# A change to a kernel

A Trainium2 kernel in raw Bass. Each change is traced through the code before it is run; then its result is given, and at the end why.

## The inputs

From the reference program:

~~~python
kernel_name = 'mk_gnn_preln_d4_gnn_r32_41b06c'
~~~

The reference program's inputs, by name, type and shape:

~~~text
x: float32 [3125, 96]
src: int32 [103125]
dst: int32 [103125]
edge_attr_64: float32 [103125, 64]
edge_weight: float32 [103125]
L1_gnn_W_e: float32 [256, 96]
L1_gnn_b_e: float32 [96]
L1_gnn_W_n: float32 [256, 96]
L1_gnn_b_n: float32 [96]
L2_gnn_W1: float32 [96, 96]
L2_gnn_b1: float32 [96]
L2_gnn_W2: float32 [96, 96]
L2_gnn_b2: float32 [96]
L2_gnn_gn1_w: float32 [96]
L2_gnn_gn1_b: float32 [96]
L2_gnn_gn1_a: float32 [96]
L2_gnn_gn2_w: float32 [96]
L2_gnn_gn2_b: float32 [96]
L2_gnn_gn2_a: float32 [96]
L3_gnn_W1: float32 [96, 96]
L3_gnn_b1: float32 [96]
L3_gnn_W2: float32 [96, 96]
L3_gnn_b2: float32 [96]
~~~

## The kernel

This version passes the check below. Parts that the changes do not touch are left out, as marked.

~~~python
from contextlib import ExitStack
import concourse.bass as bass
from concourse import mybir
F32, F16, BF16 = mybir.dt.float32, mybir.dt.float16, mybir.dt.bfloat16
I32, I16 = mybir.dt.int32, mybir.dt.int16
ALU = mybir.AluOpType
ACT = mybir.ActivationFunctionType
AX = mybir.AxisListType
P = 128
N, D, E, DE = 3125, 96, 103125, 64
NT = -(-N // P)
NP = NT * P
LAST = N - (NT - 1) * P
ET = 896
EG = ET // P
WIN = 8
NW = NP // WIN
WPT = P // WIN
WC = WIN * NT
CH = 4
FEW = CH - 1
GW = 4
NG = NW // GW
GT = 2 * (GW - 1) + CH
FRONT = 2 * (GW - 1)
SWB = 4
WSLOT = (0, 1, 2, 0, 1, 2, 0, 1)
SE = 6
NS = 135
LONG = 4
NL = -(-NS // LONG)
TS = NS * SE
TAIL = -(-E // P) - (NS - 1) * SE
QW = 32
NO_NODE = 4000
H0 = 450
TCLAMP = -(-E // P)
ETC = TCLAMP + 16
ETB = TCLAMP + CH
ETK = FRONT + TCLAMP + GT + 2
NOCOL = -1.0
BIAS, MANTISSA = 127, 23
WTOP = 14
TINY = 1e-30
# ... lines 45 to 49 left out
RING = 5
EVAC0 = 7
TG = ((0, 7), (7, 13), (13, 19), (19, 25))
LOSCALE = 2048.0
HSCALE = 4096.0
NORM_MAX, LN_MAX = 56.0, 9.75
FIRST = 6
AB = 6
SQ = 3
# ... lines 59 to 62 left out
    def sb(self, name, shape, dt):
        return self.ctx.enter_context(self.nc.sbuf_tensor(f"{self.stage}_{name}", shape, dt))
    def ps(self, name, shape, dt=F32):
        return self.ctx.enter_context(self.nc.psum_tensor(f"{self.stage}_{name}", shape, dt))
    def sem(self, name):
        return self.ctx.enter_context(self.nc.semaphore(f"{self.stage}_{name}"))
class Chain:
    def __init__(self, eng, sem):
        self.eng, self.sem, self.n = eng, sem, 0
# ... lines 72 to 77 left out
        self.eng, self.sem, self.n = eng, sem, 0
# ... lines 79 to 92 left out
        most = m.sb("most", [P, EG], F32)
        rowno = m.sb("rowno", [P, P], F32)
        colno = m.sb("colno", [P, P], F32)
        ident = m.sb("ident", [P, P], F32)
        ones = m.sb("ones", [P, P], F32)
        spread = m.sb("spread", [P, 2, EG, P], F32)
        up = m.sb("up", [P, ET], F32)
        down = m.sb("down", [P, ET], F32)
        low = m.sb("low", [P, GW], F32)
        high = m.sb("high", [P, GW], F32)
# ... lines 103 to 106 left out
        pair = CT[:, 0:2, :].rearrange("p t d -> p (t d)")[:, 0:6 * ETK].rearrange("p (a t z) -> p a t z", a=3, z=2)
        rest = CT[:, 3, 0:2 * ETK].bitcast(F32)
        largest = m.sb("largest", [P, 1], F32)
        largest_row = m.sb("largest_row", [1, 1], F32)
        bits = m.sb("bits", [P, 1], I32)
        scale = m.sb("scale", [P, 1], I32)
# ... lines 113 to 118 left out
        base = m.sb("base", [P, NS], F32)
# ... lines 120 to 123 left out
        wide = m.ps("wide", [P, 2 * P])
# ... lines 125 to 133 left out
        s_big = m.sem("largest_weights_found")
        s_wide = m.sem("largest_weight_spread")
# ... lines 136 to 276 left out
def build_matrices(nc, tab_d, pair_d, key, smod, weight, CT, indeg, spare, later, C_d, W_d):
    NCOL = 3
    HALF = WC // 2
    with ExitStack() as ctx:
# ... lines 281 to 285 left out
        ident = m.sb("ident", [P, P], F16)
# ... lines 287 to 291 left out
        CW = NP // 2
        Wtwo = [words[:, CW + 2 * WC * r:CW + 2 * WC * (r + 1)] for r in range(2)] + [m.sb("Wtwo", [P, 2 * WC], F32)[:, :]]
        M = [words[:, 0:CW].bitcast(F16).rearrange("p (c i a z) -> p c i a z", c=CH, i=GW, z=2),
             m.sb("M", [P, CH, GW, HALF, 2], F16)]
        S = m.sb("S", [P, 2, PARTS, GT, P // 2, 2], F16)
# ... lines 297 to 303 left out
        win = m.ps("win", [P, 4, 512])
        tp = m.ps("tp", [P, 4, 8, P], F16)
# ... lines 306 to 314 left out
        s_evac = m.sem("window_out")
# ... lines 316 to 323 left out
        def group_range(eng, regs, g):
            eng.load(regs, tab[0:1, bass.ds(g, 1), :])
            why = "edge_ranges clamps the tables"
            first = nc.s_assert_within(eng.snap(regs[0]), 0, FRONT + TCLAMP, skip_runtime_bounds_check_because=why)
# ... lines 328 to 330 left out
        def window_range(eng, regs, g, i):
# ... lines 332 to 334 left out
            first = nc.s_assert_within(eng.snap(regs[0]), 0, FRONT + TCLAMP, skip_runtime_bounds_check_because=why)
            end = nc.s_assert_within(eng.snap(regs[1]), 1, FRONT + TCLAMP + 1, skip_runtime_bounds_check_because=why)
# ... lines 337 to 414 left out
        def _(dve):
            dve.wait_ge(s_const, 5)
            nc.vector.tensor_tensor(ident[:, :], rowh, colsS[:, :, :].rearrange("p a b -> p (a b)"), ALU.is_equal).then_inc(s_ready, 1)
# ... lines 418 to 425 left out
            def sources(b, r, turn):
                dve.wait_ge(s_sw[r], turn * 16 + 16)
                nc.vector.tensor_tensor(S[:, b, 0, :, :, :], colsS[:, :, :].unsqueeze(1).to_broadcast(TILE),
                                        sw[:, r, 0, :, :].unsqueeze(2).to_broadcast(TILE), ALU.is_equal).then_inc(s_hot, 1)
# ... lines 430 to 438 left out
            def one_more(b, i, t):
# ... lines 440 to 443 left out
                nc.vector.tensor_tensor(kx[:, :], key[:, bass.ds(t, 1)], base, ALU.subtract).then_inc(s_xstep, 1)
                nc.vector.tensor_copy(wx[:, 0:1], weight[:, bass.ds(t, 1)]).then_inc(s_xstep, 1)
                nc.vector.tensor_tensor(Sx[:, 0, :], colsS[:, :, :].rearrange("p a b -> p (a b)"),
                                        smod[:, bass.ds(t, 1)].to_broadcast([P, P]), ALU.is_equal).then_inc(s_xstep, 1)
                dve.wait_ge(s_xstep, n + 3)
                nc.vector.tensor_tensor(Mx[:, :], colsM[:, :, :].rearrange("p a b -> p (a b)"),
                                        kx[:, :].to_broadcast([P, WC]), ALU.is_equal).then_inc(s_xstep, 1)
                nc.vector.tensor_tensor(restx[:, 0:1], weight[:, bass.ds(t, 1)], wx[:, 0:1], ALU.subtract).then_inc(s_xstep, 1)
# ... lines 452 to 454 left out
                nc.vector.tensor_tensor(Sx[:, 1:PARTS, :], Sx[:, 0, :].unsqueeze(1).to_broadcast([P, PARTS - 1, P]),
                                        wx[:, :].unsqueeze(2).to_broadcast([P, PARTS - 1, P]), ALU.mult).then_inc(s_xmade, 1)
            def group(b, r, g, turn):
# ... lines 458 to 467 left out
                with dve.If(past > 1):
                    with dve.Fori(0, GW) as i:
                        first, end = window_range(dve, regs, g, i)
# ... lines 471 to 478 left out
        def _(pe):
            pe.sem_inc(s_built, 2 * GW)
            pe.sem_inc(s_xused, 1)
            pe.sem_inc(s_evac, EVAC0)
# ... lines 483 to 493 left out
            def products(b, i, tiles):
                for u in tiles:
                    for part in range(PARTS):
                        out = win[:, i, 0:WC] if part == 0 else win[:, i, WC:2 * WC]
                        mm = pe.matmul(out, S[:, b, part, 2 * i + u, :, :].rearrange("p a z -> p (a z)"),
# ... lines 499 to 502 left out
            def more_products(i):
                for part in range(PARTS):
                    out = win[:, i, 0:WC] if part == 0 else win[:, i, WC:2 * WC]
                    mm = pe.matmul(out, Sx[:, part, :], Mx[:, :], start=False, stop=False, skip_group_check=True)
                return mm
            def turn(j, b, g):
                first, end = TG[g]
                pe.wait_ge(s_ct, j * len(TG) + g + 1)
                if g == 0:
                    pe.wait_ge(s_evac, j * (2 * WPT) + 2 * WPT + EVAC0 - 1)
                for k in range(first, end):
                    mm = pe.transpose(tp[:, g, k - first, :],
                                      Cblk[:, b, k, :] if isinstance(b, int) else
                                      Cblk[:, bass.ds(b, 1), k, :].rearrange("p o d -> p (o d)"), ident[:, :])
                mm.then_inc(s_tp, 1)
            def node_tile(j, before, old):
                for q in range(WPT // GW):
# ... lines 520 to 522 left out
                    for i in range(GW):
                        w = g * GW + i
                        pe.wait_ge(s_evac, 2 * w + 1)
# ... lines 526 to 528 left out
                        with pe.If(past > 1):
                            first, ends = group_range(pe, regs, g)
                            with pe.If(ends[i] > first + (2 * i + CH)):
                                with pe.Fori(first + (2 * i + CH), ends[i], 1):
# ... lines 533 to 536 left out
                        if before is not None and i == 1:
                            turn(before, old, q)
            node_tile(0, None, 0)
            with pe.Fori(0, NT // 2) as pair:
                with pe.Fori(0, 2) as old:
                    node_tile(pair * 2 + old + 1, pair * 2 + old, old)
            for g in range(len(TG)):
                turn(NT - 1, 0, g)
        @block.scalar
        def _(act):
            act.preload_act_table(ACT.Copy)
            def turned(j, g):
                first, end = TG[g]
                act.wait_ge(s_tp, j * len(TG) + g + 1)
                nc.scalar.activation(CT[:, bass.ds(j, 1), first * P:end * P],
                                     tp[:, g, 0:end - first, :].rearrange("p k d -> p (k d)").unsqueeze(1), ACT.Copy,
                                     accum_out=indeg[:, bass.ds(j * len(TG) + g, 1)]).then_inc(s_ct, 1)
            def node_tile(j, b, before):
                act.wait_ge(s_cst[b], (j - b) * 8 + 1)
                for u in range(WPT):
                    act.wait_ge(s_built, j * WPT + u + 1 + 2 * GW)
                    nc.scalar.activation(Cblk[:, b, :, u * WIN:(u + 1) * WIN],
                                         win[:, u % 4, 0:WC].rearrange("p (d k) -> p k d", d=WIN),
                                         ACT.Copy, scale=0.5).then_inc(s_evac, 1)
# ... lines 561 to 567 stand in the diff
            node_tile(0, 0, False)
            with act.Fori(0, NT // 2) as pair:
                node_tile(pair * 2 + 1, 1, True)
                node_tile(pair * 2 + 2, 0, True)
            for g in range(len(TG)):
                turned(NT - 1, g)
def layernorm_relu(nc, do, act_do, x, out, stat, scratch, eps=LN_EPS):
    mean, var, rstd = stat[:, 0, :], stat[:, 1, :], stat[:, 2, :]
    do(nc.vector.tensor_reduce(mean, x, AX.X, ALU.add))
    do(nc.vector.tensor_scalar(mean, mean, 1.0 / D, None, ALU.mult))
    do(nc.vector.tensor_tensor(out, x, mean.unsqueeze(2).to_broadcast([P, NT, D]), ALU.subtract))
    do(nc.vector.tensor_tensor(scratch, out, out, ALU.mult))
    do(nc.vector.tensor_reduce(var, scratch, AX.X, ALU.add))
    do(nc.vector.tensor_scalar(var, var, 1.0 / D, eps, ALU.mult, ALU.add))
    act_do()
    do(nc.vector.reciprocal(rstd, rstd))
    do(nc.vector.scalar_tensor_tensor(out, out, 0.0, rstd.unsqueeze(2).to_broadcast([P, NT, D]), ALU.max, ALU.mult))
def propagate(nc, x_in, x, CT, indeg, src_cols, We, be, Wn, bn, ident, first, P_d, Q_d):
    D2 = 2 * D
    LAST_STEP = (K_STEPS - 1) * NT
    TURN, PROD = 7, 8
    STEPS = NT + PROD
    with ExitStack() as ctx:
# ... lines 591 to 593 left out
        pairs = m.sb("U", [P, 2, NT, D2 + 2], F16)
        U = pairs[:, :, :, 0:D2].rearrange("p b k (a f) -> p b k a f", a=2)
        stat = m.sb("stat", [P, 3, NT], F32)
# ... lines 597 to 605 left out
        bias = m.sb("bias", [P, D2], F32)
# ... lines 607 to 612 left out
        acc = m.ps("acc", [P, RING, 512])
        tp = m.ps("tp", [P, 512])
# ... lines 615 to 621 left out
        s_c = m.sem("iotas_made")
        s_h = m.sem("h_made")
        s_tp = m.sem("h_turned")
        s_hT = m.sem("turned_h_out")
        s_pr = m.sem("term_products_done")
# ... lines 627 to 629 left out
        s_var = m.sem("root_wanted")
        s_root = m.sem("root_made")
        s_u = m.sem("part_pairs_made")
        s_acc = m.sem("products_done")
# ... lines 634 to 641 left out
        def _(sp):
# ... lines 643 to 645 left out
            for i, (w, b) in enumerate(((We, be), (Wn, bn))):
                sp.dma_start(Wt[:, 0, i * D:(i + 1) * D], w[0:D, :]).then_inc(s_w, 16)
                sp.dma_start(Wt[:, 1, i * D:(i + 1) * D], w[D:2 * D, :]).then_inc(s_w, 16)
                sp.dma_start(bias[:, i * D:(i + 1) * D],
                             b.rearrange("(o f) -> o f", o=1).to_broadcast([P, D])).then_inc(s_w, 16)
            sp.dma_start(first[:, :], src_cols[:, 0:SE]).then_inc(s_w, 16)
# ... lines 652 to 662 left out
        def _(pool):
            small = dict(allow_small_or_imprecise_dtypes=True)
            nc.gpsimd.iota(ident[:, :], pattern=[[1, P]], base=0, channel_multiplier=0, **small).then_inc(s_c, 1)
            nc.gpsimd.iota(rowno[:, :], pattern=[[0, 1]], base=0, channel_multiplier=1, **small).then_inc(s_c, 1)
        @block.vector
        def _(dve):
            did = Count(dve, s_v)
            def do(ins):
                did.after(did.put(ins))
            def centre(q):
# ... lines 673 to 676 left out
                nc.vector.tensor_tensor(h[:, t, :], x[:, t, :], mean[:, t].unsqueeze(2).to_broadcast([P, 5, D]),
                                        ALU.subtract).then_inc(s_xc, 1)
            def variance(q):
# ... lines 680 to 682 left out
                nc.vector.tensor_scalar(var[:, t], var[:, t], 1.0 / D, LN_EPS, ALU.mult, ALU.add).then_inc(s_var, 1)
            def first_values(q):
                t = slice(5 * q, 5 * q + 5)
                dve.wait_ge(s_root, q + 2)
# ... lines 687 to 690 left out
            def first_rests(q):
                t = slice(5 * q, 5 * q + 5)
                dve.wait_ge(s_hi, q + 1)
                nc.vector.tensor_tensor(h[:, t, :], h[:, t, :], U[:, 0, t, 0, :], ALU.subtract).then_inc(s_d, 1)
            nc.vector.memset(pairs[:, 0, :, D2:D2 + 1], 1.0)
            do(nc.vector.tensor_reduce(dc[:, :], indeg[:, :].rearrange("p (j g) -> p j g", g=len(TG)), AX.X, ALU.add))
            nc.vector.tensor_scalar(dc[:, :], dc[:, :], 2.0, 1.0, ALU.mult, ALU.max).then_inc(s_var, 1)
            centre(0)
            dve.wait_ge(s_root, 1)
# ... lines 700 to 712 left out
            dve.wait_ge(s_c, 2)
            do(nc.vector.tensor_scalar(ident[:, :], ident[:, :], rowno[:, :], None, ALU.is_equal))
            def whole(k, n):
                dve.wait_ge(s_lo, n + k + 1 + RING)
                nc.vector.tensor_tensor(s[:, k % RING, :], lo[:, k % RING, :], acc[:, k % RING, 0:D], ALU.add).then_inc(s_s, 1)
# ... lines 718 to 787 left out
        def _(act):
# ... lines 789 to 818 left out
            def low(k, n):
                act.wait_ge(s_acc, n + k + 1)
                if n == 0:
                    nc.scalar.activation(dr[:, k:k + 1], acc[:, k % RING, D2:D2 + 1], ACT.Sqrt, scale=2.0)
                nc.scalar.activation(lo[:, k % RING, :], acc[:, k % RING, D:2 * D], ACT.Copy,
                                     scale=1.0 / LOSCALE).then_inc(s_lo, 1)
# ... lines 825 to 846 left out
            def step(nxt, n):
                for k in range(NT + 1):
# ... lines 849 to 852 left out
                    if k >= 1:
                        act.wait_ge(s_d, n + k + 5)
                        nc.scalar.activation(U[:, nxt, k - 1, 1, :], d[:, (k - 1) % RING, :], ACT.Copy,
                                             scale=LOSCALE).then_inc(s_u, 1)
# ... lines 857 to 862 left out
        def _(pe):
# ... lines 864 to 868 left out
            def node_tile(cur, k, n):
                pe.wait_ge(s_lo, n + k + 1)
                pe.wait_ge(s_s, n + k + 1)
                for t in range(NT):
                    if k == 0:
                        pe.wait_ge(s_u, n + t + 1)
                    mm = product(cur, k, t, D2 + 1 if n == 0 else D2)
                mm.then_inc(s_acc, 1)
            def first_step():
# ... lines 878 to 883 left out
                for k in range(RING):
                    for t in range(20, NT):
                        mm = product(0, k, t, D2 + 1)
# ... lines 887 to 918 left out
def gated_edges(nc, src_cols, dst_cols, w_cols, attr, We, Wn, tabs_d, base_d, row_d, P_d, Q_d, ident, first_srcs, x, wdeg):
    D2 = 2 * D
    DK = DE + QW
    DG = D + 2
    with ExitStack() as ctx:
# ... lines 924 to 931 left out
        base = m.sb("base", [P, NS], F32)
# ... lines 933 to 949 left out
        G = m.sb("G", [P, 2, SE, DG], F32)
        zp = [m.ps(f"zp{h}", [P, SE, 256]) for h in range(2)]
        turn = [zp[h][:, :, :].rearrange("p (b u) f -> p b (u f)", u=2) for h in range(2)]
        sums_of = m.ps("acc", [P, 512])
        acc = [sums_of[:, h * QW:(h + 1) * QW] for h in range(2)]
# ... lines 955 to 959 left out
        s_c = m.sem("iotas_made")
# ... lines 961 to 964 left out
        s_hT = m.sem("turned_onehots_made")
# ... lines 966 to 974 left out
        s_acc = m.sem("sums_accumulated")
# ... lines 976 to 984 left out
        s_turn = m.sem("sums_turned")
# ... lines 986 to 1248 left out
        def _(pe):
# ... lines 1250 to 1324 left out
            for k in range(NT):
                q = k // 5
                mm = pe.transpose(turn[q // 3][:, q % 3, k % 5 * DG:(k % 5 + 1) * DG], aggT[:, k * P:(k + 1) * P],
# ... lines 1328 to 1330 left out
def turn_plan():
    slots, turned, out = {}, 0, 0
    for n in range(FIRST, NT):
        for half in range(2):
            ready = 0 if n == FIRST and half == 0 else max(FIRST - 1, n - 2 + half)
            outs = [out] if out < turned and (n, half) != (FIRST + 1, 0) else []
            turn = turned if turned <= ready else None
# ... lines 1338 to 1341 left out
def residual_gcn(nc, x, ident, C_d, layers):
    slots, last = turn_plan()
    halves = (range(0, NT // 2), range(NT // 2, NT))
    with ExitStack() as ctx:
# ... lines 1346 to 1350 left out
        U = m.sb("U", [P, NT, 2, D], F16)
        ones = m.sb("ones", [P, P], F32)
# ... lines 1353 to 1357 left out
        up = m.sb("up", [P, D], I32)
        down = m.sb("down", [P, D], I32)
        stat = m.sb("stat", [P, 3, NT], F32)
# ... lines 1361 to 1365 left out
        bound, more, bits = off, sq_off, var.bitcast(I32)
        acc = m.ps("acc", [P, FIRST, 512])
        tp = m.ps("tp", [P, 512])
        pr = m.ps("pr", [P, 512])
        first_mean, tot = pr[:, D:2 * D], acc[:, 1, 0:2 * D]
        NL = len(layers)
# ... lines 1372 to 1378 left out
        s_var = m.sem("root_wanted")
        s_root = m.sem("root_made")
        s_h = m.sem("h_made")
        s_hi = m.sem("high_parts_made")
        s_U = m.sem("part_pairs_made")
        s_acc = m.sem("aggregates_done")
# ... lines 1385 to 1387 left out
        s_hT = m.sem("turned_out")
        s_pr = m.sem("products_done")
# ... lines 1390 to 1396 left out
        def piece(q):
            return slice(5 * q, 5 * q + 5)
# ... lines 1399 to 1423 left out
        def _(dve):
            did = Count(dve, s_v)
            mean_x, var_x, rstd = stat[:, 0, :], stat[:, 1, :], stat[:, 2, :]
            def wide(v, n=5):
# ... lines 1428 to 1448 left out
            def low(i, q):
                t = piece(q)
                dve.wait_ge(s_hi, 5 * i + q + 1)
                nc.vector.tensor_tensor(U[:, t, 1, :], h[:, t, :], U[:, t, 0, :], ALU.subtract).then_inc(s_U, 1)
# ... lines 1453 to 1561 left out
        def _(act):
            act.preload_act_table(ACT.Sqrt)
            def squared(q):
                act.wait_ge(s_xc, q + 1)
                nc.scalar.activation(cv[:, piece(q), :], h[:, piece(q), :], ACT.Square).then_inc(s_xq, 1)
            def root(q):
                act.wait_ge(s_var, q + 1)
                nc.scalar.sqrt(stat[:, 2, piece(q)], stat[:, 1, piece(q)]).then_inc(s_root, 1)
            def high(i, q):
                act.wait_ge(s_h, 5 * i + q + 1)
                nc.scalar.activation(U[:, piece(q), 0, :], h[:, piece(q), :], ACT.Copy).then_inc(s_hi, 1)
            def lows(i, n):
                act.wait_ge(s_acc, i * NT + n + 1)
                if n >= AB:
                    act.wait_ge(s_tp, i * NT + n - AB + 1)
                nc.scalar.activation(agg[:, n % AB, :], acc[:, n % FIRST, D:2 * D], ACT.Copy).then_inc(s_lo, 1)
            def turned(i, n):
                act.wait_ge(s_tp, i * NT + n + 1)
                if n >= 2:
                    act.wait_ge(s_pr, i * NT + n - 1)
                nc.scalar.activation(hT[:, n % 2, :], tp[0:D, 0:P], ACT.Copy).then_inc(s_hT, 1)
# ... lines 1583 to 1598 left out
            for i in range(NL):
# ... lines 1600 to 1615 left out
                act.wait_ge(s_var, 5 + i + 1)
                nc.scalar.sqrt(sd, var).then_inc(s_root, 1)
# ... lines 1618 to 1621 left out
        def _(pe):
# ... lines 1623 to 1625 left out
            def turn(i, n):
                pe.wait_ge(s_agg, i * NT + n + 1)
                if n >= 1:
                    pe.wait_ge(s_hT, i * NT + n)
                pe.transpose(tp[0:D, 0:P], agg[:, n % AB, :], ident[:, :]).then_inc(s_tp, 1)
            def weigh(i, n):
                pe.wait_ge(s_hT, i * NT + n + 1)
# ... lines 1633 to 1636 left out
                pe.matmul(pr[:, 0:D], hT[:, n % 2, :], W[:, i, :], start=True, stop=True).then_inc(s_pr, 1)
            pe.wait_ge(s_C[0], 16 * FIRST)
            for i in range(NL):
                for q in range(4):
                    pe.wait_ge(s_U, 5 * i + q + 1)
# ... lines 1642 to 1644 left out
                pe.wait_ge(s_U, 5 * i + 5)
                for j in range(FIRST):
                    for k in range(20, NT):
                        mm = product(j, k)
                    mm.then_inc(s_acc, 1)
                for n in range(FIRST, NT):
                    for half in range(2):
                        outs, t = slots[n, half]
                        if n == FIRST + 1 and half == 0:
                            pe.wait_ge(s_cv, i * NT + 1)
                            pe.matmul(first_mean, ones[:, :], cv[:, 0, :], start=True, stop=True).then_inc(s_mid, 1)
                        for out in outs:
                            weigh(i, out)
                        if t is not None:
                            turn(i, t)
                        if half == 0:
                            if i == 0:
                                for q, (first, end) in enumerate(CG):
                                    if n == first:
                                        pe.wait_ge(s_C[q], 16 * (end - first))
                            pe.wait_ge(s_agg, i * NT + n - FIRST + 1)
                        for k in halves[half]:
                            mm = product(n, k)
                    mm.then_inc(s_acc, 1)
                for t in range(last, NT - 1):
                    weigh(i, t)
                turn(i, NT - 1)
                weigh(i, NT - 1)
                pe.wait_ge(s_sum, (i + 1) * (NT - 3))
                pe.matmul(tot, ones[:, :], total[:, :, :].rearrange("p a f -> p (a f)"), start=True, stop=False,
                          skip_group_check=True)
                for n, rows in ((NT - 2, P), (NT - 1, LAST)):
                    pe.wait_ge(s_cv, i * NT + n + 1)
                    pe.matmul(tot[:, 0:D], ones[0:rows, :], cv[0:rows, n, :], start=False, stop=(n == NT - 1),
                              skip_group_check=True)
                    pe.wait_ge(s_sq, i * NT + n + 1)
                    mm = pe.matmul(tot[:, D:2 * D], ones[0:rows, :], sq[0:rows, n % SQ, :], start=False, stop=(n == NT - 1),
                                   skip_group_check=True)
                mm.then_inc(s_tot, 1)
def stream_plan(orders, slots):
    holder, last, uses, loads = [None] * slots, [None] * slots, [], []
    for u, j in enumerate(j for order in orders for j in order):
        hit = j in holder
        if not hit:
            s = holder.index(None) if None in holder else min(range(slots), key=lambda q: last[q])
            loads.append((j, s, last[s]))
            holder[s] = j
        s = holder.index(j)
        last[s] = u
# ... lines 1694 to 1712 stand in the diff
        bias = m.sb("bias", [P, 2, D], F32)
        stat = m.sb("stat", [P, 3, NT], F32)
# ... lines 1715 to 1737 stand in the diff
        s_e = m.sem("exponentials_made")
        s_st = m.sem("out_stored")
        s_fin = m.sem("out_made")
        block = ctx.enter_context(nc.Block())
        GROUPS = NT // 5
        landed, seen = [], {}
# ... lines 1744 to 1749 stand in the diff
        def _(sp):
            for i, (w, b) in enumerate(layers):
                sp.dma_start(W[:, i, :], w).then_inc(s_par, 16)
                sp.dma_start(bias[:, i, :], b.rearrange("(o f) -> o f", o=1).to_broadcast([P, D])).then_inc(s_par, 16)
# ... lines 1754 to 1761 stand in the diff
                             x[:, group(g), :]).then_inc(s_st, 16)
            sp.wait_ge(s_st, 16 * GROUPS)
        @block.gpsimd
        def _(pool):
            nc.gpsimd.iota(colno[:, :], pattern=[[1, P]], base=0, channel_multiplier=0,
# ... lines 1767 to 1772 stand in the diff
            def root(n):
                def wait():
                    dve.sem_inc(s_var, 1)
                    dve.wait_ge(s_root, n)
                return wait
            def log_softmax(g):
                t = group(g)
                top, tot = stat[:, 0, t], stat[:, 1, t]
                do(nc.vector.tensor_reduce(top, h[:, t, :], AX.X, ALU.max))
                do(nc.vector.tensor_tensor(h[:, t, :], h[:, t, :], top.unsqueeze(2).to_broadcast([P, 5, D]), ALU.subtract))
                dve.sem_inc(s_exp, 1)
                do(nc.vector.tensor_tensor(x[:, t, :], x[:, t, :], h[:, t, :], ALU.add))
                dve.wait_ge(s_e, 2 * g + 1)
                do(nc.vector.tensor_reduce(tot, ex[:, :, :], AX.X, ALU.add))
                dve.sem_inc(s_exp, 1)
# ... lines 1788 to 1885 stand in the diff
                        nc.scalar.activation(ex[:, :, :], h[:, group(g), :], ACT.Exp).then_inc(s_e, 1)
                        act.wait_ge(s_exp, 2 * g + 2)
                        nc.scalar.activation(stat[:, 2, group(g)], stat[:, 1, group(g)], ACT.Ln).then_inc(s_e, 1)
# ... lines 1889 to 1924 stand in the diff
                    if i == 0 and n >= TURN + 1:
                        product(1, n - TURN - 1)
                if i == 0:
                    for k in range(NT - TURN, NT + 1):
# ... lines 1929 to 1934 stand in the diff
    pair_d = nc.dram_tensor("edge_pairs", [P, PARTS, 2 * ETK], F16, kind="Internal").ap()
    tabs_d = nc.dram_tensor("step_table", [1, NL, 2 * LONG], I16, kind="Internal").ap()
    base_d = nc.dram_tensor("step_bases", [P, NS], F32, kind="Internal").ap()
    Q_d = nc.dram_tensor("target_terms", [NP, 2 * D], F32, kind="Internal").ap()
    C_d = nc.dram_tensor("C_blocks", [NT, P, NP], F16, kind="Internal").ap()
    W_d = nc.dram_tensor("W_blocks", [NT, P, NP], F32, kind="Internal").ap()
    row_d = nc.dram_tensor("target_rows", [1, ET * P], I16, kind="Internal").ap()
    P_d = nc.dram_tensor("source_terms", [NP, 2 * D], F32, kind="Internal").ap()
    with ExitStack() as outer:
        o = Scope(nc, outer, "nodes")
        xs = o.sb("x", [P, NT, D], F32)
        ident = o.sb("ident", [P, P], F32)
        first = o.sb("first_sources", [P, SE], I32)
        unscale = o.sb("unscale", [P, 1], F32)
        with ExitStack() as inner:
            g = Scope(nc, inner, "graph")
            indeg = g.sb("indeg", [P, NT * len(TG)], F32)
            CT = g.sb("CT", [P, NT, NP], F16)
            with ExitStack() as ctx:
# ... lines 1954 to 1957 left out
                edge_ranges(nc, src_cols, dst_cols, dst_rows, w_cols, tab_d, tabs_d, base_d, row_d, pair_d, key, smod, weight, unscale, CT)
                build_matrices(nc, tab_d, pair_d, key, smod, weight, CT, indeg, xs, ident, C_d, W_d)
            propagate(nc, x, xs, CT, indeg, src_cols, We, be, Wn, bn, ident, first, P_d, Q_d)
        wdeg = o.sb("wdeg", [P, NT], F32)
        gated_edges(nc, src_cols, dst_cols, w_cols, attr, We, Wn, tabs_d, base_d, row_d, P_d, Q_d, ident, first, xs, wdeg)
        residual_gcn(nc, xs, ident, C_d, ((W1, b1, g1w, g1b, g1a), (W2, b2, g2w, g2b, g2a)))
        weighted_gcn(nc, xs, W_d, wdeg, unscale, ((V1, c1), (V2, c2)), out)
# ... lines 1965 to 2000 left out
~~~

## The check

Each version is built for the chip and then run in the instruction-level simulator with its race detector on. The run must end, and the outputs must be finite and agree with the reference within bounds. A version can fail by a data race, a semaphore race, a deadlock, NaN or inf, wrong values, a read of memory that it has not written, or a refusal by the build. The simulator fills memory that was never written with NaN and refuses most reads of bytes that still belong to an earlier tile.

## Change 1, to the kernel above

~~~diff
--- before.py
+++ after.py
@@ -561,7 +561,9 @@
                     r, done = WSLOT[u // 2], WSLOT[:u // 2].count(WSLOT[u // 2])
                     if u % 2 == 0:
                         act.wait_ge(s_wst[r], j * (16 * WSLOT.count(r)) + 16 * done + 1)
-                    nc.scalar.activation(Wtwo[r][:, u % 2 * WC:(u % 2 + 1) * WC], win[:, u % 4, WC:2 * WC], ACT.Copy).then_inc(s_evac, 1)
+                    nc.scalar.activation(Wtwo[r].rearrange("p (k w d) -> p w k d", w=2, d=WIN)[:, u % 2, :, :],
+                                         win[:, u % 4, WC:2 * WC].rearrange("p (d k) -> p k d", d=WIN),
+                                         ACT.Copy).then_inc(s_evac, 1)
                     if before and u % GW == 2:
                         turned(j - 1, u // GW)
             act.wait_ge(s_ready, 2)
@@ -1694,19 +1696,29 @@
         uses.append((j, s, not hit))
     return uses, loads
 def weighted_gcn(nc, x, W_d, wdeg, unscale, layers, out):
-    RW = 9
+    RW = 8
     RT = 3
-    KA = 16
+    KD = 16
     TURN = 2
     NL = len(layers)
     orders = (list(range(NT)), list(range(NT))[::-1])
     uses, loads = stream_plan(orders, RW)
     with ExitStack() as ctx:
         m = Scope(nc, ctx, "layer3")
-        ring = m.sb("ring", [P, RW, P, NT], F32)
-        turn = m.sb("turn", [P, RT, NT, P], F32)
+        ring = m.sb("ring", [P, RW, WPT // 2, NT, 2 * WIN], F32)
+        turn = m.sb("turn", [P, RT, NT, 2, P], F16)
         h = m.sb("h", [P, NT, D], F32)
         V = m.sb("V", [P, NL, NT, D], F32)
+        U = m.sb("U", [P, NT, 2, D], F16)
+        ones = m.sb("ones", [1, P], F32)
+        scaled_W = m.sb("scaled_W", [P, NT - KD, P], F32)
+        most = m.sb("most", [P, 6], F32)
+        row = m.sb("row", [1, 1], F32)
+        bits = m.sb("bits", [P, 1], I32)
+        up = m.sb("up", [P, NL + 1], I32)
+        down = m.sb("down", [P, NL + 1], I32)
+        scale = m.sb("scale", [P, 1], F32)
+        back = m.sb("back", [P, NL], F32)
         ident = m.sb("ident", [P, P], F32)
         colno = m.sb("colno", [P, P], F32)
         W = m.sb("W", [D, 2, D], F32)
@@ -1715,23 +1727,24 @@
         dinv = m.sb("dinv", [P, NT], F32)
         pos = m.sb("pos", [P, NT], F32)
         hT = m.sb("hT", [D, 2, P], F32)
-        part = m.sb("part", [P, 2, D], F32)
+        part = m.sb("part", [P, 2, 2, D], F32)
         ex = m.sb("ex", [P, 5, D], F32)
         tp = m.ps("tp", [P, 4, 512])
         acc = m.ps("acc", [P, 4, 512])
         s_par = m.sem("parameters_loaded")
         s_W = [m.sem(f"W_slot{s}_loaded") for s in range(RW)]
-        s_turn = m.sem("W_by_source_tile_first")
-        s_turn2 = m.sem("W_by_source_tile_rest")
+        s_turn = m.sem("W_high_parts")
+        s_low = m.sem("W_low_parts_first")
+        s_low2 = m.sem("W_low_parts_rest")
         s_c = m.sem("iotas_made")
         s_v = m.sem("dve_chain")
         s_var = m.sem("root_wanted")
         s_root = m.sem("root_made")
-        s_h = m.sem("h_made")
+        s_big = m.sem("bounds_wanted_and_h_made")
         s_tp = m.sem("h_turned")
-        s_hT = m.sem("turned_h_out")
-        s_pr = m.sem("hV_done")
-        s_V = m.sem("scaled_made")
+        s_hT = m.sem("turned_h_and_high_parts_out")
+        s_pr = m.sem("hV_and_bounds_done")
+        s_V = m.sem("scaled_and_part_pairs_made")
         s_acc = m.sem("aggregates_done")
         s_o = m.sem("conv_tiles_made")
         s_exp = m.sem("exponentials_wanted")
@@ -1744,6 +1757,17 @@
         for j, s, load in uses:
             seen[s] = seen.get(s, 0) + 16 * load
             landed.append(seen[s])
+        wide, spread = tp[0:1, 3, 256:256 + P], tp[:, 3, 256 + P:257 + P]
+        def by_tile(s, k):
+            return ring[:, s, :, k, :].rearrange("p v k d -> p k v d")
+        def two(u, part, k):
+            return turn[:, u % RT, k, part, :].rearrange("p k (v d) -> p k v d", d=2 * WIN)
+        def pair(u, part, k, v):
+            return turn[:, u % RT, k, part, v * 2 * WIN:(v + 1) * 2 * WIN]
+        def low_made(eng, u):
+            eng.wait_ge(s_low2, 6 * min(u + 1, RT) + 2 * max(0, u + 1 - RT))
+            if u >= RT:
+                eng.wait_ge(s_low, u - RT + 1)
         def group(g):
             return slice(NT - 5 * (g + 1), NT - 5 * g)
         @block.sync
@@ -1754,8 +1778,8 @@
             for j, s, freed in loads:
                 if freed is not None:
                     sp.wait_ge(s_turn, freed + 1)
-                    sp.wait_ge(s_turn2, freed + 1)
-                sp.dma_start(ring[:, s, :, :].rearrange("p d k -> p (d k)"), W_d[j, :, :]).then_inc(s_W[s], 16)
+                    low_made(sp, freed)
+                sp.dma_start(ring[:, s, :, :, :].rearrange("p v k d -> p (v k d)"), W_d[j, :, :]).then_inc(s_W[s], 16)
             for g in range(GROUPS):
                 sp.wait_ge(s_fin, g + 1)
                 sp.dma_start(out.rearrange("(k p) f -> p k f", p=P)[:, group(g), :],
@@ -1767,6 +1791,23 @@
                            allow_small_or_imprecise_dtypes=True).then_inc(s_c, 1)
             nc.gpsimd.iota(ident[:, :], pattern=[[0, P]], base=0, channel_multiplier=1,
                            allow_small_or_imprecise_dtypes=True).then_inc(s_c, 1)
+            nc.gpsimd.memset(ones[:, :], 1.0).then_inc(s_c, 1)
+            made = 0
+            for u, (j, s, load) in enumerate(uses):
+                pool.wait_ge(s_turn, u + 1)
+                for first in ((0, KD - 8, KD) if u < RT else (KD,)):
+                    end = NT if first == KD else first + 8
+                    k = slice(first, end)
+                    if made:
+                        pool.wait_ge(s_low2, made)
+                    nc.gpsimd.tensor_tensor(scaled_W[:, 0:end - first, :].rearrange("p k (v d) -> p k v d", d=2 * WIN),
+                                            by_tile(s, k),
+                                            scale[:, :].unsqueeze(2).unsqueeze(3).to_broadcast([P, end - first, WPT // 2, 2 * WIN]),
+                                            ALU.mult).then_inc(s_low2, 1)
+                    made += 2
+                    pool.wait_ge(s_low2, made - 1)
+                    nc.gpsimd.tensor_tensor(turn[:, u % RT, k, 1, :], scaled_W[:, 0:end - first, :], turn[:, u % RT, k, 0, :],
+                                            ALU.subtract).then_inc(s_low2, 1)
         @block.vector
         def _(dve):
             do = Chain(dve, s_v)
@@ -1788,98 +1829,137 @@
                 dve.wait_ge(s_e, 2 * g + 2)
                 nc.vector.tensor_tensor(x[:, t, :], x[:, t, :], stat[:, 2, t].unsqueeze(2).to_broadcast([P, 5, D]),
                                         ALU.subtract).then_inc(s_fin, 1)
-            def by_source(u):
+            def low(u):
                 j, s, load = uses[u]
-                if load:
-                    dve.wait_ge(s_W[s], landed[u])
-                if u >= RT:
-                    dve.wait_ge(s_acc, u - RT + 1)
-                nc.vector.tensor_copy(turn[:, u % RT, KA:, :],
-                                      ring[:, s, :, KA:].rearrange("p d k -> p k d")).then_inc(s_turn2, 1)
-            def piece(u, k):
-                j, s, load = uses[u]
-                if k == KA:
-                    dve.wait_ge(s_W[s], landed[u])
-                one = nc.vector.tensor_copy(turn[:, u % RT, k, :], ring[:, s, :, k])
-                if k == NT - 1:
-                    one.then_inc(s_turn2, 1)
-            dve.wait_ge(s_c, 2)
+                k = slice(0, KD)
+                dve.wait_ge(s_turn, u + 1)
+                for v in range(WPT // 2):
+                    one = nc.vector.scalar_tensor_tensor(pair(u, 1, k, v), ring[:, s, v, k, :], scale[:, :], pair(u, 0, k, v),
+                                                         ALU.mult, ALU.subtract)
+                one.then_inc(s_low, 1)
+            def largest(n):
+                do(nc.vector.tensor_reduce(most[:, 5:6], wdeg[:, :] if n == 0 else most[:, 0:5], AX.X, ALU.max,
+                                           apply_absolute_value=True))
+                dve.sem_inc(s_big, 1)
+            def largest_row(n):
+                dve.wait_ge(s_pr, n * (NT + 2) + 1)
+                do(nc.vector.tensor_reduce(row[:, :], wide, AX.X, ALU.max))
+                dve.sem_inc(s_big, 1)
+            def powers(n):
+                dve.wait_ge(s_pr, n * (NT + 2) + 2)
+                do(nc.vector.tensor_scalar(most[:, 5:6], spread, TINY, None, ALU.max))
+                do(nc.vector.tensor_scalar(bits[:, :], most[:, 5:6].bitcast(I32), MANTISSA, None, ALU.logical_shift_right))
+                do(nc.vector.tensor_scalar(up[:, n:n + 1], bits[:, :], -1.0, float(2 * BIAS + WTOP), ALU.mult, ALU.add))
+                do(nc.vector.tensor_scalar(up[:, n:n + 1], up[:, n:n + 1], MANTISSA, None, ALU.logical_shift_left))
+                do(nc.vector.tensor_scalar(bits[:, :], bits[:, :], float(-WTOP), None, ALU.add))
+                do(nc.vector.tensor_scalar(down[:, n:n + 1], bits[:, :], MANTISSA, None, ALU.logical_shift_left))
+                if n == 0:
+                    do(nc.vector.tensor_tensor(scale[:, :], unscale[:, :], up[:, 0:1].bitcast(F32), ALU.mult))
+                dve.sem_inc(s_big, 1)
+                if n > 0:
+                    do(nc.vector.tensor_tensor(back[:, n - 1:n], down[:, 0:1].bitcast(F32), down[:, n:n + 1].bitcast(F32),
+                                               ALU.mult))
+            def reach(i, q):
+                t = slice(5 * q, 5 * q + 5)
+                dve.wait_ge(s_V, i * (NT + 5) + 5 * q + 5)
+                do(nc.vector.tensor_reduce(most[:, q:q + 1], V[:, i, t, :].rearrange("p t f -> p (t f)"), AX.X, ALU.max,
+                                           apply_absolute_value=True))
+            def rests(i):
+                largest(i + 1)
+                largest_row(i + 1)
+                powers(i + 1)
+                for q in range(5):
+                    t = slice(5 * q, 5 * q + 5)
+                    dve.wait_ge(s_hT, (i + 1) * NT + 5 * i + q + 1)
+                    nc.vector.scalar_tensor_tensor(U[:, t, 1, :], V[:, i, t, :], up[:, i + 1:i + 2].bitcast(F32), U[:, t, 0, :],
+                                                   ALU.mult, ALU.subtract).then_inc(s_V, 1)
+            dve.wait_ge(s_c, 3)
             do(nc.vector.tensor_tensor(ident[:, :], ident[:, :], colno[:, :], ALU.is_equal))
+            largest(0)
             do(nc.vector.tensor_scalar(dinv[:, :], wdeg[:, :], 1.0, None, ALU.add))
             do(nc.vector.tensor_scalar(pos[:, :], dinv[:, :], 0.0, None, ALU.is_gt))
             do(nc.vector.tensor_scalar(dinv[:, :], dinv[:, :], 1e-30, None, ALU.max))
+            largest_row(0)
             root(1)()
             do(nc.vector.reciprocal(dinv[:, :], dinv[:, :]))
             do(nc.vector.tensor_tensor(dinv[:, :], dinv[:, :], pos[:, :], ALU.mult))
+            powers(0)
             layernorm_relu(nc, do, root(2), x[:, :, :], h[:, :, :], stat, V[:, 0, :, :])
             def scaled(i, k):
-                dve.wait_ge(s_pr, i * NT + k + 1)
+                dve.wait_ge(s_pr, i * NT + 2 * i + k + 3)
                 nc.vector.tensor_scalar(V[:, i, k, :], tp[:, k % 4, P:P + D], dinv[:, k:k + 1], None,
                                         ALU.mult).then_inc(s_V, 1)
             dve.wait_ge(s_par, 16 * 2 * NL)
-            dve.sem_inc(s_h, 1)
+            dve.sem_inc(s_big, 1)
             for k in range(NT):
                 scaled(0, k)
-                if k >= KA:
-                    piece(0, k)
-            for u in range(1, RT):
-                by_source(u)
+                if k % 5 == 4 and k > 4:
+                    reach(0, k // 5 - 1)
+            reach(0, 4)
+            rests(0)
             for i in range(NL):
                 base = i * NT
                 for n, j in enumerate(orders[i]):
                     dve.wait_ge(s_acc, base + n + 1)
-                    if base + n + RT < NL * NT:
-                        by_source(base + n + RT)
-                    if n == 0:
-                        dve.wait_ge(s_V, base + NT)
-                    do(nc.vector.scalar_tensor_tensor(part[:, n % 2, :], acc[:, n % 4, 0:D], unscale[:, :], V[:, i, j, :],
-                                                      ALU.mult, ALU.add))
-                    nc.vector.scalar_tensor_tensor(h[:, j, :], part[:, n % 2, :], dinv[:, j:j + 1], bias[:, i, :],
+                    do(nc.vector.scalar_tensor_tensor(part[:, n % 2, 0, :], acc[:, n % 4, D:2 * D], back[:, i:i + 1],
+                                                      V[:, i, j, :], ALU.mult, ALU.add))
+                    do(nc.vector.scalar_tensor_tensor(part[:, n % 2, 1, :], acc[:, n % 4, 0:D], back[:, i:i + 1],
+                                                      part[:, n % 2, 0, :], ALU.mult, ALU.add))
+                    nc.vector.scalar_tensor_tensor(h[:, j, :], part[:, n % 2, 1, :], dinv[:, j:j + 1], bias[:, i, :],
                                                    ALU.mult, ALU.add).then_inc(s_o, 1)
                     if i == 0 and n >= TURN + 1:
                         scaled(1, n - TURN - 1)
+                        if (n - TURN - 1) % 5 == 4 and n - TURN - 1 > 4:
+                            reach(1, (n - TURN - 1) // 5 - 1)
+                    if base + n + RT < NL * NT:
+                        low(base + n + RT)
                     if i == 1 and n % 5 == 4:
                         dve.wait_ge(s_o, base + n + 1)
                         log_softmax(n // 5)
                 if i == 0:
                     for k in range(NT - TURN - 1, NT):
                         scaled(1, k)
+                        if k % 5 == 4:
+                            reach(1, k // 5 - 1)
+                    reach(1, 4)
+                    rests(1)
         @block.scalar
         def _(act):
-            act.wait_ge(s_var, 1)
-            nc.scalar.sqrt(dinv[:, :], dinv[:, :]).then_inc(s_root, 1)
-            act.wait_ge(s_var, 2)
-            nc.scalar.sqrt(stat[:, 2, :], stat[:, 1, :]).then_inc(s_root, 1)
-            def by_source(u):
+            def high(u):
                 j, s, load = uses[u]
                 if load:
                     act.wait_ge(s_W[s], landed[u])
                 if u >= RT:
                     act.wait_ge(s_acc, u - RT + 1)
-                nc.scalar.activation(turn[:, u % RT, 0:KA, :], ring[:, s, :, 0:KA].rearrange("p d k -> p k d"),
-                                     ACT.Copy).then_inc(s_turn, 1)
-            def piece(u, k):
-                j, s, load = uses[u]
-                if k == 0:
-                    act.wait_ge(s_W[s], landed[u])
-                one = nc.scalar.activation(turn[:, u % RT, k, :], ring[:, s, :, k], ACT.Copy)
-                if k == KA - 1:
-                    one.then_inc(s_turn, 1)
+                k = slice(0, NT)
+                nc.scalar.activation(two(u, 0, k), by_tile(s, k), ACT.Copy, scale=scale[:, :]).then_inc(s_turn, 1)
+            def highs(i):
+                act.wait_ge(s_big, 3 * i + 7)
+                for q in range(5):
+                    t = slice(5 * q, 5 * q + 5)
+                    nc.scalar.activation(U[:, t, 0, :], V[:, i, t, :], ACT.Copy,
+                                         scale=up[:, i + 1:i + 2].bitcast(F32)).then_inc(s_hT, 1)
+            act.wait_ge(s_var, 1)
+            nc.scalar.sqrt(dinv[:, :], dinv[:, :]).then_inc(s_root, 1)
+            act.wait_ge(s_big, 3)
+            high(0)
+            act.wait_ge(s_var, 2)
+            nc.scalar.sqrt(stat[:, 2, :], stat[:, 1, :]).then_inc(s_root, 1)
+            high(1)
             def turned(i, k):
                 act.wait_ge(s_tp, i * NT + k + 1)
                 nc.scalar.activation(hT[:, k % 2, :], tp[0:D, k % 4, 0:P], ACT.Copy if i == 0 else ACT.Relu).then_inc(s_hT, 1)
             for k in range(NT):
                 turned(0, k)
-                if k >= NT - KA:
-                    piece(0, k - (NT - KA))
-            for u in range(1, RT):
-                by_source(u)
+            highs(0)
+            for u in range(2, RT):
+                high(u)
             for i in range(NL):
                 for n in range(NT):
                     if i == 0 and n >= TURN:
                         turned(1, n - TURN)
                     if i * NT + n + RT < NL * NT:
-                        by_source(i * NT + n + RT)
+                        high(i * NT + n + RT)
                     if i == 1 and n % 5 == 4:
                         g = n // 5
                         act.wait_ge(s_exp, 2 * g + 1)
@@ -1889,36 +1969,46 @@
                 if i == 0:
                     for k in range(NT - TURN, NT):
                         turned(1, k)
+                    highs(1)
         @block.tensor
         def _(pe):
             pe.wait_ge(s_par, 16 * 2 * NL)
             def turned(i, k):
                 if k >= 4:
-                    pe.wait_ge(s_V, i * NT + k - 3)
+                    pe.wait_ge(s_V, i * (NT + 5) + k - 3)
                 if i == 1:
                     pe.wait_ge(s_o, k + 1)
                 pe.transpose(tp[0:D, k % 4, 0:P], h[:, k, :], ident[:, :]).then_inc(s_tp, 1)
             def product(i, k):
-                pe.wait_ge(s_hT, i * NT + k + 1)
+                pe.wait_ge(s_hT, i * (NT + 5) + k + 1)
                 pe.matmul(tp[:, k % 4, P:P + D], hT[:, k % 2, :], W[:, i, :], start=True, stop=True).then_inc(s_pr, 1)
-            pe.wait_ge(s_h, 1)
+            def bound(n):
+                pe.wait_ge(s_big, 3 * n + (2 if n else 1))
+                pe.transpose(wide, most[:, 5:6], ident[:, :]).then_inc(s_pr, 1)
+                pe.wait_ge(s_big, 3 * n + (3 if n else 2))
+                pe.matmul(spread, ones[:, :], row[:, :], start=True, stop=True).then_inc(s_pr, 1)
+            bound(0)
+            pe.wait_ge(s_big, 4)
             for k in range(NT + 1):
                 if k < NT:
                     turned(0, k)
                 if k >= 1:
                     product(0, k - 1)
+            bound(1)
             for i in range(NL):
                 base = i * NT
                 for n in range(NT):
                     if base + n >= 4:
                         pe.wait_ge(s_o, base + n - 3)
                     pe.wait_ge(s_turn, base + n + 1)
-                    pe.wait_ge(s_turn2, base + n + 1)
+                    low_made(pe, base + n)
                     for k in range(NT):
-                        if n == 0:
-                            pe.wait_ge(s_V, base + k + 1)
-                        mm = pe.matmul(acc[:, n % 4, 0:D], turn[:, (base + n) % RT, k, :], V[:, i, k, :],
-                                       start=(k == 0), stop=(k == NT - 1))
+                        if n == 0 and k % 5 == 0:
+                            pe.wait_ge(s_V, (i + 1) * NT + 5 * i + k // 5 + 1)
+                        for half in range(2):
+                            mm = pe.matmul(acc[:, n % 4, 0:2 * D], turn[:, (base + n) % RT, k, half, :],
+                                           U[:, k, :, :].rearrange("p a f -> p (a f)"),
+                                           start=(k == 0 and half == 0), stop=(k == NT - 1 and half == 1))
                     mm.then_inc(s_acc, 1)
                     if i == 0 and n >= TURN:
                         turned(1, n - TURN)
@@ -1929,6 +2019,7 @@
                         if k < NT:
                             turned(1, k)
                         product(1, k - 1)
+                    bound(2)
 def gnn(nc, x, src_cols, dst_cols, dst_rows, attr, w_cols, We, be, Wn, bn, W1, b1, W2, b2,
         g1w, g1b, g1a, g2w, g2b, g2a, V1, c1, V2, c2, out):
     tab_d = nc.dram_tensor("group_table", [P, GW + 2], I16, kind="Internal").ap()
~~~

### Trace

1. Hunks in order.
 - `build_matrices`: the W evacuation now writes `Wtwo[r]` as (k w d).
 - `weighted_gcn` sizes: RW 9 to 8, KD=16, `ring` [P,8,8,25,16] F32, `turn` [P,3,25,2,128] F16. New: `U`, `ones`, `scaled_W`, `most`, `row`, `bits`, `up`, `down`, `scale`, `back`. `part` gains an axis. `s_turn`, `s_low`, `s_low2` and `s_big` replace `s_turn`, `s_turn2` and `s_h`.
 - Helpers: `wide`/`spread` in `tp` bank 3, `by_tile`, `two`, `pair`, `low_made`.
 - SP: reload waits. Pool: memset of `ones`, low parts. DVE: bounds, `low`, `reach`, `rests`, three-step combine. ACT: `high`, `highs`. PE: `bound`, shifted counts, two F16 matmuls per k.

2. W layout. WC=200, so `Wtwo[r]` has 400 columns = 25·2·8. Output `[:, u % 2, :, :]` is [P,25,8] with steps 16 and 1; input `(d k)` permuted is [P,25,8]. Both halves fill 400 columns. In `W_d` the eight 400-column blocks read back as (v k d) with d=16, matching `ring`'s [8,25,16]. `by_tile` gives [k,v,16], and v·16+w·8+d is the node in its tile. The store's lines are left out; they need only move the same 400 columns. Closed by `"p v k d -> p (v k d)"`.

3. Space, bytes per partition: ring 102400, turn 38400, h 9600, V 19200, U 9600, scaled_W 4608, part 1536, ex 1920, hT 1024, W and bias 1536, ident, colno and ones 1536, small tiles about 600, outer tiles about 10240. The total is about 202200, against roughly 208 KiB (212992) usable by the Trainium skill's SBUF page. It fits by about 10 KiB. PSUM keeps 4+4 banks; `wide` is columns 256 to 383 and `spread` 384, inside 512.

4. `s_low2`. Pool at u=0 runs first=0, 8, 16 with ends 8, 16, 25; `scaled_W` holds 9. Each trip increments twice, so u=0 ends at 6, u=2 at 18, u=3 at 20. `low_made(0)` waits 6, `low_made(3)` waits 18+2=20 plus `s_low` 1, `low_made(49)` waits 18+94=112 and `s_low` 47. DVE's `low(3)`..`low(49)` make 47. Pool's own order: the subtract waits `made - 1`, the next multiply waits `made`. Both the read after write and the reuse of `scaled_W` are covered.

5. Is a `turn` slot overwritten early? `high(u)` waits `s_acc` u−2, so PE has finished u−3. PE had itself waited `low_made` for u−3, so the DVE and Pool reads of part 0 were done. Part 1 writers wait `s_turn` u+1; Pool takes k 16..24 and DVE k 0..15, disjoint. DVE's eight `low` instructions signal on the last only; the skill's PSUM page gives VectorE a strict FIFO queue.

6. Ring reload: SP waits `s_turn` freed+1 and `low_made(sp, freed)`, covering ACT, Pool and DVE readers. For tile 8, slot 0, freed=0: values 1 and 6. Loads are issued in use order and each waits only on an earlier use, so no cycle. `s_W[s]` cannot have two loads in flight, as the second follows `s_turn`.

7. `s_big`: largest(0)=1, largest_row(0)=2, powers(0)=3, the explicit one before the products=4, then 5,6,7 and 8,9,10. PE `bound(0)` waits 1,2; `bound(1)` 5,6; `bound(2)` 8,9. ACT waits 3 for `high(0)`, then 7 and 10 in `highs`. All agree.

8. `s_pr`: bound 2, products 25 (27), bound 29, products 54, bound 56. `largest_row` waits 1, 28, 55; `powers` 2, 29, 56; `scaled(0,k)` k+3; `scaled(1,k)` 25+2+k+3=30+k, exactly the (k+1)th product after 29. `bound(2)` sits under `if i == 0`, so it runs once.

9. `s_V`: 25 scaled, 5 pairs, 25, 5. `reach(1,q)` waits 30+5q+5; PE waits 25+q+1, then 55+q+1; the transpose waits 30+k−3. `s_hT`: 25, 5, 25, 5; `product(1,k)` waits 30+k+1, `rests(1)` 55+q+1. Correct. The removed DVE wait on `s_V` base+NT: `reach(i, 4)` waits i·30+25 before the combine reads V.

10. Bank 3 collisions? `bound(1)` writes after `s_big` 5, which follows every `scaled(0,·)` and therefore every ACT read of `tp`. DVE reads `wide` after `s_pr`; PE writes `spread` only after `s_big` reports that read done. The next bank-3 use, `turned(0,3)`, is behind `s_big` 4; `turned(1,3)` is behind `s_o`. No overlap. `start=True` clears bits only, and no other group is open in bank 3.

11. U reuse: can `highs(1)` overwrite U while layer 0 multiplies? It waits `s_big` 10, which needs `s_pr` 56, issued by PE after all layer-0 products. The skill states that matmuls complete in program order. Closed.

12. Cycles. At i=0, trip n=10: PE multiplies 10 (needs low(10), made on DVE's trip 7), then transposes 8 (`s_o` 9, trip 8) and weighs 7 (ACT `turned(1,7)`, trip 9). DVE's trip 10 waits `scaled(1,7)`, then `low(13)`, which waits ACT's `high(13)`, which waits `s_acc` 11 already given. At n=24, `low(27)` needs `high(27)`, a ring hit for tile 22. In the tail DVE scales 22..24, `reach` 3 and 4, then `rests(1)`. At the start, ACT waits `s_big` 3, which needs PE's `bound(0)`, gated only on `s_par` and DVE; DVE's root(2) follows `powers(0)`. No cycle.

13. Numbers. For exponent field e, `up` = 2^(141−e), `down` = 2^(e−141), and TINY keeps e at 27 or more. The scaled bound lies below 2^15, under the F16 range. W is bounded by `wdeg`, assuming non-negative weights summed per target; its making is left out. `acc[0:D]` is (Whi+Wlo)·Uhi, `acc[D:2D]` (Whi+Wlo)·Ulo; both are scaled by `back` = down0·down(i+1), and V is added once. About 22 bits survive, and the sums are FP32.

14. Operands. Pool's multiply and subtract are all SBUF, with at most three free dims, as `build_matrices` uses in its `S` compare. ACT Copy takes a [P,1] `scale`; the ScalarE page allows pointer scales. `most[:, 0:5]` is filled by `reach` 0..4 before `largest(1)`; `ones` is covered by `s_c` 3; the `scale` readers are behind `s_big` 3 or `s_turn`.

15. Weighing: no fault was met. The riskiest new access is the part-1 writing split over Pool and DVE into slots PE reads; `low_made(pe, base + n)` closes it. Residual doubt lies in the `wdeg` bound on W and in builder acceptance of the pointer-scaled Copy. The forecast is that the version passes.

Verdict before the run: it passes the check (chance of passing: 84 in 100).

### Result

The version passed the check.

## Why change 1 passed

A near version was refused by the build:

~~~text
AssertionError: scalar_tensor_tensor: in0 lowers to [[25600, 128], [16, 25], [400, 8], [1, 16]], which has 3 free dimensions of more than one element; the compiler back end takes at most two besides the partition dimension (contiguous dimensions merge: slice or rearrange the operand so that they do, or issue one scalar_tensor_tensor per outer index) (the compiler back end: "ScalarTensorTensor instruction requires 2D or 3D inputs")
  line 2079, in kernel: gnn(nc, out=out, **args)
  line 2045, in gnn: weighted_gcn(nc, xs, W_d, wdeg, unscale, ((V1, c1), (V2, c2)), out)
  line 1790, in weighted_gcn: @block.gpsimd
[cut]
~~~

From that version to this one (the hunks that bear on the fault; 8 others are left out):

~~~diff
--- before.py
+++ after.py
@@ -1699,5 +1699,5 @@
     RW = 8
     RT = 3
-    KD = 14
+    KD = 16
     TURN = 2
     NL = len(layers)
@@ -1712,4 +1712,5 @@
         U = m.sb("U", [P, NT, 2, D], F16)
         ones = m.sb("ones", [1, P], F32)
+        scaled_W = m.sb("scaled_W", [P, NT - KD, P], F32)
         most = m.sb("most", [P, 6], F32)
         row = m.sb("row", [1, 1], F32)
@@ -1767,6 +1763,8 @@
         def two(u, part, k):
             return turn[:, u % RT, k, part, :].rearrange("p k (v d) -> p k v d", d=2 * WIN)
+        def pair(u, part, k, v):
+            return turn[:, u % RT, k, part, v * 2 * WIN:(v + 1) * 2 * WIN]
         def low_made(eng, u):
-            eng.wait_ge(s_low2, u + 1)
+            eng.wait_ge(s_low2, 6 * min(u + 1, RT) + 2 * max(0, u + 1 - RT))
             if u >= RT:
                 eng.wait_ge(s_low, u - RT + 1)
@@ -1795,9 +1793,20 @@
                            allow_small_or_imprecise_dtypes=True).then_inc(s_c, 1)
             nc.gpsimd.memset(ones[:, :], 1.0).then_inc(s_c, 1)
+            made = 0
             for u, (j, s, load) in enumerate(uses):
-                k = slice(0 if u < RT else KD, NT)
                 pool.wait_ge(s_turn, u + 1)
-                nc.gpsimd.scalar_tensor_tensor(two(u, 1, k), by_tile(s, k), scale[:, :], two(u, 0, k), ALU.mult,
-                                               ALU.subtract).then_inc(s_low2, 1)
+                for first in ((0, KD - 8, KD) if u < RT else (KD,)):
+                    end = NT if first == KD else first + 8
+                    k = slice(first, end)
+                    if made:
+                        pool.wait_ge(s_low2, made)
+                    nc.gpsimd.tensor_tensor(scaled_W[:, 0:end - first, :].rearrange("p k (v d) -> p k v d", d=2 * WIN),
+                                            by_tile(s, k),
+                                            scale[:, :].unsqueeze(2).unsqueeze(3).to_broadcast([P, end - first, WPT // 2, 2 * WIN]),
+                                            ALU.mult).then_inc(s_low2, 1)
+                    made += 2
+                    pool.wait_ge(s_low2, made - 1)
+                    nc.gpsimd.tensor_tensor(turn[:, u % RT, k, 1, :], scaled_W[:, 0:end - first, :], turn[:, u % RT, k, 0, :],
+                                            ALU.subtract).then_inc(s_low2, 1)
         @block.vector
         def _(dve):
@@ -1825,6 +1834,8 @@
                 k = slice(0, KD)
                 dve.wait_ge(s_turn, u + 1)
-                nc.vector.scalar_tensor_tensor(two(u, 1, k), by_tile(s, k), scale[:, :], two(u, 0, k), ALU.mult,
-                                               ALU.subtract).then_inc(s_low, 1)
+                for v in range(WPT // 2):
+                    one = nc.vector.scalar_tensor_tensor(pair(u, 1, k, v), ring[:, s, v, k, :], scale[:, :], pair(u, 0, k, v),
+                                                         ALU.mult, ALU.subtract)
+                one.then_inc(s_low, 1)
             def largest(n):
                 do(nc.vector.tensor_reduce(most[:, 5:6], wdeg[:, :] if n == 0 else most[:, 0:5], AX.X, ALU.max,
~~~

The easiest break was operand shape. The ring is laid out as `[P, RW, WPT // 2, NT, 2 * WIN]`, so `by_tile` returns (k, v, d) with steps 16, 400 and 1, and no two of these dims merge.

The near version gave that view to `nc.gpsimd.scalar_tensor_tensor`. The build refused `[16, 25], [400, 8], [1, 16]`: three free dimensions, where the message allows two besides the partition. The 25 points to Pool's first uses, with `slice(0 if u < RT else KD, NT)`. The old DVE `low` took the same view over 14 tiles and would likely be refused by the same rule; not run.

Here `low` loops over v. `ring[:, s, v, k, :]` is 16 tiles of 16 adjacent elements and merges into one run of 256. `pair(u, 1, k, v)` has two free dims, steps 256 and 1. Pool uses `tensor_tensor` instead: a multiply into `scaled_W`, still reading `by_tile`, then a subtract. The build accepted it.

The split adds a Pool-to-Pool hand-over. `pool.wait_ge(s_low2, made - 1)` orders each subtract after its multiply, and `pool.wait_ge(s_low2, made)` orders reuse of `scaled_W`. Counts then run 6, 12, 18, 20 and end at 112, as `low_made` expects. The rule deciding the near version comes from the message.

On a chip. No chip run of this version is shown, and a pass in the simulator leaves that open.

The trace in hindsight. The forecast was right. Steps 4 to 12 carried it: the recounted semaphore totals (`s_low2` 112, `s_low` 47, `s_pr` 56, `s_big` 10) agree with the code, as does the sum of about 202200 bytes. Step 14 is incomplete: it tested Pool's `tensor_tensor` and ACT's Copy, but not the free dims of `scalar_tensor_tensor` in `low`, where the near version's rule bites. Its acceptance of three free dims on Pool rested on analogy with a Vector compare whose `TILE` is left out. Step 2 rested on the left-out store and step 13 on the left-out making of `wdeg`. The result settles that the builder takes the pointer-scaled Copy and the three-dim `tensor_tensor`; the `wdeg` bound is settled only for the inputs tested.

To carry over. When a buffer's layout changes, merge each operand's dims by hand and check the count against the limit of that particular instruction: here `scalar_tensor_tensor` takes at most two free dimensions, while `tensor_tensor` was accepted with three.
